# First-group inputs and residual fed from SBUF at the mixer-to-attention hand-over, with the weight-split work on the scalar and Pool engines reordered

A Trainium2 kernel in raw Bass, reviewed for correctness before it was run.

## The reference

~~~python
import numpy as np
import jax
import jax.numpy as jnp
def _softmax(x, axis=-1):
    return jax.nn.softmax(x, axis=axis)
def _gelu(x):
    return jax.nn.gelu(x, approximate=True)
def _silu(x):
    return jax.nn.silu(x)
def _sigmoid(x):
    return jax.nn.sigmoid(x)
def _layernorm(x, axis=-1, eps=1e-05):
    m = jnp.mean(x, axis=axis, keepdims=True)
    v = jnp.var(x, axis=axis, keepdims=True)
    return (x - m) / jnp.sqrt(v + eps)
def _scatter_add(tgt, idx, src, axis=0):
    return tgt.at[idx].add(src)
def _segment_sum(src, seg, n):
    return jax.ops.segment_sum(src, seg, n)
kernel_name = 'mk_sandwich_d1_jaxref_r8_98fb61'
def setup_inputs(seed: int=0):
    np.random.seed(seed)
    _w = jnp.asarray
    def _L0_attn_setup():
        import jax, jax.numpy as jnp
        import numpy as np
        def log_g(x):
            return jnp.where(x >= 0.0, jnp.log(jax.nn.relu(x) + 0.5), -jax.nn.softplus(-x))
        def _reference_tuple_inner(x, W_hg, W_out):
            H = W_hg.shape[0] // 2
            hg = jnp.einsum('btd,hd->bth', x, W_hg)
            hidden, gate = (hg[..., :H], hg[..., H:])
            log_coeffs = -jax.nn.softplus(gate)
            log_values = -jax.nn.softplus(-gate) + log_g(hidden)
            def combine(p1, p2):
                logA1, logB1 = p1
                logA2, logB2 = p2
                return (logA2 + logA1, jnp.logaddexp(logA2 + logB1, logB2))
            logA, logB = jax.lax.associative_scan(combine, (log_coeffs, log_values), axis=1)
            h = jnp.exp(logB)
            h_n = h[:, -1:]
            out = jnp.einsum('bth,oh->bto', h, W_out)
            return (out, h_n)
        key = jax.random.key(seed)
        k_x, k_w1, k_w2 = jax.random.split(key, 3)
        B, T, D_in, H, D_out = (4, 512, 128, 128, 128)
        x = jax.random.normal(k_x, (B, T, D_in), dtype=jnp.float32)
        W_hg = jax.random.normal(k_w1, (2 * H, D_in), dtype=jnp.float32) / np.sqrt(D_in)
        W_out = jax.random.normal(k_w2, (D_out, H), dtype=jnp.float32) / np.sqrt(H)
        return {'x': x, 'W_hg': W_hg, 'W_out': W_out}
    _L0_attn_in = _L0_attn_setup()
    def _L0_ffn_setup():
        import jax, jax.numpy as jnp
        import numpy as np
        DIM = 128
        DEPTH = 2
        HEADS = 8
        DIM_HEAD = 64
        WINDOW = 64
        INNER = HEADS * DIM_HEAD
        HID = int(DIM * 4 * 2 / 3)
        B, N = (2, 1024)
        QK_SCALE = 8.0
        def shift_token(t):
            t1, t2 = jnp.split(t, 2, axis=-1)
            t2 = jnp.pad(t2, ((0, 0), (1, 0), (0, 0)))[:, :-1]
            return jnp.concatenate([t1, t2], axis=-1)
        def l2norm(t):
            return t / jnp.clip(jnp.linalg.norm(t, axis=-1, keepdims=True), 1e-12)
        def rotate_half(x):
            x1, x2 = jnp.split(x, 2, axis=-1)
            return jnp.concatenate([-x2, x1], axis=-1)
        def rotary_xpos(q, k):
            n = q.shape[-2]
            half_idx = jnp.arange(0, DIM_HEAD, 2, dtype=jnp.float32)
            inv_freq = 1.0 / 10000.0 ** (half_idx / DIM_HEAD)
            t = jnp.arange(n, dtype=jnp.float32)
            freqs = t[:, None] * inv_freq[None, :]
            freqs = jnp.concatenate([freqs, freqs], axis=-1)
            base = (half_idx + 0.4 * DIM_HEAD) / (1.4 * DIM_HEAD)
            power = (t - n // 2) / float(WINDOW // 2)
            scale = base[None, :] ** power[:, None]
            scale = jnp.concatenate([scale, scale], axis=-1)
            cos, sin = (jnp.cos(freqs), jnp.sin(freqs))
            q = q * cos * scale + rotate_half(q) * sin * scale
            k = k * cos / scale + rotate_half(k) * sin / scale
            return (q, k)
        def local_attention(q, k, v):
            b, h, n, d = q.shape
            w = n // WINDOW
            bq = q.reshape(b, h, w, WINDOW, d) * QK_SCALE
            bk = k.reshape(b, h, w, WINDOW, d)
            bv = v.reshape(b, h, w, WINDOW, d)
            def look_around(t):
                p = jnp.pad(t, ((0, 0), (0, 0), (1, 0), (0, 0), (0, 0)))
                return jnp.concatenate([p[:, :, :w], p[:, :, 1:]], axis=3)
            bk, bv = (look_around(bk), look_around(bv))
            bt = jnp.arange(n).reshape(w, WINDOW)
            btp = jnp.pad(bt, ((1, 0), (0, 0)), constant_values=-1)
            btk = jnp.concatenate([btp[:w], btp[1:]], axis=1)
            sim = jnp.einsum('bhwid,bhwjd->bhwij', bq, bk)
            i = bt[:, :, None]
            j = btk[:, None, :]
            mask = (i < j) | (i > j + WINDOW) | (j == -1)
            sim = jnp.where(mask, -jnp.finfo(sim.dtype).max, sim)
            attn = jax.nn.softmax(sim, axis=-1)
            out = jnp.einsum('bhwij,bhwjd->bhwid', attn, bv)
            return out.reshape(b, h, n, d)
        def _layer(x, wqkv, qs, ksc, wo, lg, lb, w1, b1, w2, b2):
            b, n, _ = x.shape
            h = shift_token(x)
            qkv = h @ wqkv
            q, k, v = jnp.split(qkv, 3, axis=-1)
            to_heads = lambda t: t.reshape(b, n, HEADS, DIM_HEAD).transpose(0, 2, 1, 3)
            q, k, v = (to_heads(q), to_heads(k), to_heads(v))
            q = l2norm(q) * qs
            k = l2norm(k) * ksc
            q, k = rotary_xpos(q, k)
            o = local_attention(q, k, v)
            o = o.transpose(0, 2, 1, 3).reshape(b, n, INNER)
            x = x + o @ wo
            h = shift_token(x)
            mu = h.mean(-1, keepdims=True)
            var = h.var(-1, keepdims=True)
            h = (h - mu) / jnp.sqrt(var + 1e-05) * lg + lb
            h = h @ w1 + b1
            a, g = jnp.split(h, 2, axis=-1)
            h = a * jax.nn.gelu(g, approximate=False)
            x = x + h @ w2 + b2
            return x
        key = jax.random.key(seed)
        ks = jax.random.split(key, 6)
        return {'x': jax.random.normal(ks[0], (B, N, DIM), jnp.float32), 'wqkv': jax.random.normal(ks[1], (DEPTH, DIM, 3 * INNER), jnp.float32) * 0.02, 'q_scale': jnp.ones((DEPTH, DIM_HEAD), jnp.float32), 'k_scale': jnp.ones((DEPTH, DIM_HEAD), jnp.float32), 'wo': jax.random.normal(ks[2], (DEPTH, INNER, DIM), jnp.float32) * 0.02, 'ln_g': jnp.ones((DEPTH, DIM), jnp.float32), 'ln_b': jnp.zeros((DEPTH, DIM), jnp.float32), 'w1': jax.random.normal(ks[3], (DEPTH, DIM, 2 * HID), jnp.float32) * 0.02, 'b1': jnp.zeros((DEPTH, 2 * HID), jnp.float32), 'w2': jax.random.normal(ks[4], (DEPTH, HID, DIM), jnp.float32) * 0.02, 'b2': jnp.zeros((DEPTH, DIM), jnp.float32)}
    _L0_ffn_in = _L0_ffn_setup()
    _d = {'L0_attn_x': _L0_attn_in['x'], 'L0_attn_W_hg': _L0_attn_in['W_hg'], 'L0_attn_W_out': _L0_attn_in['W_out'], 'L0_ffn_wqkv': _L0_ffn_in['wqkv'], 'L0_ffn_q_scale': _L0_ffn_in['q_scale'], 'L0_ffn_k_scale': _L0_ffn_in['k_scale'], 'L0_ffn_wo': _L0_ffn_in['wo'], 'L0_ffn_ln_g': _L0_ffn_in['ln_g'], 'L0_ffn_ln_b': _L0_ffn_in['ln_b'], 'L0_ffn_w1': _L0_ffn_in['w1'], 'L0_ffn_b1': _L0_ffn_in['b1'], 'L0_ffn_w2': _L0_ffn_in['w2'], 'L0_ffn_b2': _L0_ffn_in['b2']}
    _x0 = _d['L0_attn_x']
    _d['L0_attn_x'] = jax.random.normal(jax.random.fold_in(jax.random.key(seed), 1), (1, 2048, 128), dtype=_x0.dtype)
    del _x0
    return _d
def reference(L0_attn_x, L0_attn_W_hg, L0_attn_W_out, L0_ffn_wqkv, L0_ffn_q_scale, L0_ffn_k_scale, L0_ffn_wo, L0_ffn_ln_g, L0_ffn_ln_b, L0_ffn_w1, L0_ffn_b1, L0_ffn_w2, L0_ffn_b2):
    def _L0_attn_ref(x, W_hg, W_out):
        import jax, jax.numpy as jnp
        import numpy as np
        def log_g(x):
            return jnp.where(x >= 0.0, jnp.log(jax.nn.relu(x) + 0.5), -jax.nn.softplus(-x))
        def _reference_tuple_inner(x, W_hg, W_out):
            H = W_hg.shape[0] // 2
            hg = jnp.einsum('btd,hd->bth', x, W_hg)
            hidden, gate = (hg[..., :H], hg[..., H:])
            log_coeffs = -jax.nn.softplus(gate)
            log_values = -jax.nn.softplus(-gate) + log_g(hidden)
            def combine(p1, p2):
                logA1, logB1 = p1
                logA2, logB2 = p2
                return (logA2 + logA1, jnp.logaddexp(logA2 + logB1, logB2))
            logA, logB = jax.lax.associative_scan(combine, (log_coeffs, log_values), axis=1)
            h = jnp.exp(logB)
            h_n = h[:, -1:]
            out = jnp.einsum('bth,oh->bto', h, W_out)
            return (out, h_n)
        return _reference_tuple_inner(x, W_hg, W_out)[0]
    def _L0_ffn_ref(x, wqkv, q_scale, k_scale, wo, ln_g, ln_b, w1, b1, w2, b2):
        import jax, jax.numpy as jnp
        import numpy as np
        DIM = 128
        DEPTH = 2
        HEADS = 8
        DIM_HEAD = 64
        WINDOW = 64
        INNER = HEADS * DIM_HEAD
        HID = int(DIM * 4 * 2 / 3)
        B, N = (2, 1024)
        QK_SCALE = 8.0
        def shift_token(t):
            t1, t2 = jnp.split(t, 2, axis=-1)
            t2 = jnp.pad(t2, ((0, 0), (1, 0), (0, 0)))[:, :-1]
            return jnp.concatenate([t1, t2], axis=-1)
        def l2norm(t):
            return t / jnp.clip(jnp.linalg.norm(t, axis=-1, keepdims=True), 1e-12)
        def rotate_half(x):
            x1, x2 = jnp.split(x, 2, axis=-1)
            return jnp.concatenate([-x2, x1], axis=-1)
        def rotary_xpos(q, k):
            n = q.shape[-2]
            half_idx = jnp.arange(0, DIM_HEAD, 2, dtype=jnp.float32)
            inv_freq = 1.0 / 10000.0 ** (half_idx / DIM_HEAD)
            t = jnp.arange(n, dtype=jnp.float32)
            freqs = t[:, None] * inv_freq[None, :]
            freqs = jnp.concatenate([freqs, freqs], axis=-1)
            base = (half_idx + 0.4 * DIM_HEAD) / (1.4 * DIM_HEAD)
            power = (t - n // 2) / float(WINDOW // 2)
            scale = base[None, :] ** power[:, None]
            scale = jnp.concatenate([scale, scale], axis=-1)
            cos, sin = (jnp.cos(freqs), jnp.sin(freqs))
            q = q * cos * scale + rotate_half(q) * sin * scale
            k = k * cos / scale + rotate_half(k) * sin / scale
            return (q, k)
        def local_attention(q, k, v):
            b, h, n, d = q.shape
            w = n // WINDOW
            bq = q.reshape(b, h, w, WINDOW, d) * QK_SCALE
            bk = k.reshape(b, h, w, WINDOW, d)
            bv = v.reshape(b, h, w, WINDOW, d)
            def look_around(t):
                p = jnp.pad(t, ((0, 0), (0, 0), (1, 0), (0, 0), (0, 0)))
                return jnp.concatenate([p[:, :, :w], p[:, :, 1:]], axis=3)
            bk, bv = (look_around(bk), look_around(bv))
            bt = jnp.arange(n).reshape(w, WINDOW)
            btp = jnp.pad(bt, ((1, 0), (0, 0)), constant_values=-1)
            btk = jnp.concatenate([btp[:w], btp[1:]], axis=1)
            sim = jnp.einsum('bhwid,bhwjd->bhwij', bq, bk)
            i = bt[:, :, None]
            j = btk[:, None, :]
            mask = (i < j) | (i > j + WINDOW) | (j == -1)
            sim = jnp.where(mask, -jnp.finfo(sim.dtype).max, sim)
            attn = jax.nn.softmax(sim, axis=-1)
            out = jnp.einsum('bhwij,bhwjd->bhwid', attn, bv)
            return out.reshape(b, h, n, d)
        def _layer(x, wqkv, qs, ksc, wo, lg, lb, w1, b1, w2, b2):
            b, n, _ = x.shape
            h = shift_token(x)
            qkv = h @ wqkv
            q, k, v = jnp.split(qkv, 3, axis=-1)
            to_heads = lambda t: t.reshape(b, n, HEADS, DIM_HEAD).transpose(0, 2, 1, 3)
            q, k, v = (to_heads(q), to_heads(k), to_heads(v))
            q = l2norm(q) * qs
            k = l2norm(k) * ksc
            q, k = rotary_xpos(q, k)
            o = local_attention(q, k, v)
            o = o.transpose(0, 2, 1, 3).reshape(b, n, INNER)
            x = x + o @ wo
            h = shift_token(x)
            mu = h.mean(-1, keepdims=True)
            var = h.var(-1, keepdims=True)
            h = (h - mu) / jnp.sqrt(var + 1e-05) * lg + lb
            h = h @ w1 + b1
            a, g = jnp.split(h, 2, axis=-1)
            h = a * jax.nn.gelu(g, approximate=False)
            x = x + h @ w2 + b2
            return x
        for l in range(DEPTH):
            x = _layer(x, wqkv[l], q_scale[l], k_scale[l], wo[l], ln_g[l], ln_b[l], w1[l], b1[l], w2[l], b2[l])
        return x
    x = L0_attn_x
    x = x + _layernorm(_L0_attn_ref(_layernorm(x, axis=-1), L0_attn_W_hg, L0_attn_W_out), axis=-1)
    x = x + _layernorm(_L0_ffn_ref(_layernorm(x, axis=-1), L0_ffn_wqkv, L0_ffn_q_scale, L0_ffn_k_scale, L0_ffn_wo, L0_ffn_ln_g, L0_ffn_ln_b, L0_ffn_w1, L0_ffn_b1, L0_ffn_w2, L0_ffn_b2), axis=-1)
    return x
_drawn_inputs = setup_inputs
def setup_inputs(seed=0):
    import zlib
    import numpy as np
    out = dict(_drawn_inputs(seed))
    spreads = {'L0_ffn_q_scale': (1.0, 0.6),
     'L0_ffn_k_scale': (1.0, 0.6),
     'L0_ffn_ln_g': (1.0, 0.6),
     'L0_ffn_ln_b': (0.0, 0.8),
     'L0_ffn_b1': (0.0, 0.8),
     'L0_ffn_b2': (0.0, 0.8)}
    factors = {'L0_ffn_w1': 7.473, 'L0_ffn_w2': 7.205}
    for name, (base, spread) in spreads.items():
        noise = np.random.default_rng([zlib.crc32(name.encode()), seed]).standard_normal(out[name].shape)
        drawn = base * np.exp(spread * noise) if base else spread * noise
        out[name] = jnp.asarray(drawn.astype(out[name].dtype))
    for name, factor in factors.items():
        out[name] = (out[name] * factor).astype(out[name].dtype)
    return out
~~~

## The kernel before

This version passed the check below.

Parts that the change does not touch are left out, as marked.

~~~python
from contextlib import ExitStack
import numpy as np
import concourse.bass as bass
from concourse import mybir
F32 = mybir.dt.float32
F32R = mybir.dt.float32r
BF16 = mybir.dt.bfloat16
I32 = mybir.dt.int32
ALU = mybir.AluOpType
ACT = mybir.ActivationFunctionType
AX = mybir.AxisListType
P = 128
DIM = 128
N = 2048
HEADS, DH, WINDOW = 8, 64, 64
INNER = HEADS * DH
PAIRS = HEADS // 2
HID = int(DIM * 4 * 2 / 3)
DEPTH = 2
TILES = N // P
GT = 4
GROUPS = TILES // GT
GTOK = GT * P
LAST = DEPTH * GROUPS
CHUNKS = [(0, 128), (128, 128), (256, HID - 256)]
TAIL = HID - 256
TABW = 4 * DH
MASKED = -1.0e30
LN_EPS = 1e-5
NORM_FLOOR = 1e-24
RSQRT_SEED = 0x5F3759DF
CHAIN = {0: 51, 1: 54}
# ... lines 33 to 52 left out
def sandwich_kernel(nc, x, w_hg_t, w_out_t, wqkv, wo, ln_g, ln_b, w1, b1, w2, b2,
                    tables, head_scales, consts, out):
    ctx = ExitStack()
    with ctx:
        def sb(name, shape, dt=F32):
            return ctx.enter_context(nc.sbuf_tensor(name, shape, dt))
        def sem(name):
            return ctx.enter_context(nc.semaphore(name))
        group_in = nc.dram_tensor("group_in", (LAST, 1 + GTOK, DIM), F32, kind="Internal").ap()
        def tiles_of(ap):
            return ap.rearrange("(k p) d -> p k d", p=P)
        def group_tiles(ap, g):
            return ap[:, GT * g:GT * g + GT, :] if isinstance(g, int) else ap[:, bass.ds(GT * g, GT), :]
        def by_group(ap):
            return ap.rearrange("(g k p) d -> g p k d", k=GT, p=P)
# ... lines 68 to 70 left out
        mask_bf = [sb(f"mask_bf{i}", [P, GT * P], BF16) for i in range(2)]
        zeros = sb("zeros", [P, P])
        w_hg_raw = sb("w_hg_raw", [P, 2 * P])
        w_hg_hi, w_hg_lo = sb("w_hg_hi", [P, 2 * P], F32R), sb("w_hg_lo", [P, 2 * P], F32R)
# ... lines 75 to 86 left out
        x_in = sb("x_in", [P, TILES, DIM])
        normed = sb("normed", [P, TILES, DIM])
        act_t_hi = sb("act_t_hi", [P, GTOK], F32R)
        act_t_lo = sb("act_t_lo", [P, GTOK], F32R)
# ... lines 91 to 95 left out
        scan_carry = sb("scan_carry", [P, 1])
        h_tok = sb("h_tok", [P, GT, DIM])
        x_res = sb("x_res", [P, GT, DIM])
        tab_raw = sb("tab_raw", [P, GT, TABW])
        tab = sb("tab", [P, GT, TABW])
# ... lines 101 to 130 left out
        bank = [ctx.enter_context(nc.psum_tensor(f"bank{i}", [P, 512], F32)) for i in range(4)]
        upper = ctx.enter_context(nc.psum_tensor("upper", [P, 4, 512], F32))
# ... lines 133 to 136 left out
        s_bank = bank[5:7]
        misc_bank = bank[7]
        pt_bank = s_bank
        o_bank = bank[2]
        up_bank = [(bank[3], bank[4]), (bank[0], bank[1]), (bank[7], bank[2])]
        ht_bank, h2t_bank = bank[3], bank[4]
        y_bank = bank[3]
        init_done = sem("init_done")
        consts_in, w_mix_in, w_ffn_in = sem("consts_in"), sem("w_mix_in"), sem("w_ffn_in")
        x_in_done = [sem(f"x_in_done{g}") for g in range(GROUPS)]
        w_big_in, hidden_read, x1_ready = sem("w_big_in"), sem("hidden_read"), sem("x1_ready")
        const_bf, w_mix_split, w_split = sem("const_bf"), sem("w_mix_split"), sem("w_split")
        zero_row, zeros_ready = sem("zero_row"), sem("zeros_ready")
        w_mix_high, w_high = sem("w_mix_high"), sem("w_high")
        xn_ready, xnt_done, xnt_hi, xnt_lo = sem("xn_ready"), sem("xnt_done"), sem("xnt_hi"), sem("xnt_lo")
        hg_done, sig_done, scan_done = sem("hg_done"), sem("sig_done"), sem("scan_done")
        mixed, mix_done, k_carried = sem("mixed"), sem("mix_done"), sem("k_carried")
        early_moved = sem("early_moved")
        xf_ready, xf_stored = sem("xf_ready"), sem("xf_stored")
        h_in, tab_in = sem("h_in"), sem("tab_in")
        res_in = [sem(f"res_in{i}") for i in range(GT)]
        v_mid_in = [sem(f"v_mid_in{i}") for i in range(GT)]
        tab_ready = sem("tab_ready")
        ht_done, ht_hi, ht_lo = sem("ht_done"), sem("ht_hi"), sem("ht_lo")
        q_done, k_done, v_done = sem("q_done"), sem("k_done"), sem("v_done")
        q_rot, k_rot, squared, rn_ready = sem("q_rot"), sem("k_rot"), sem("squared"), sem("rn_ready")
        rot_added, rot_scaled = sem("rot_added"), sem("rot_scaled")
        qt_done, kt_done, q_saved, k_saved, v_saved = sem("qt_done"), sem("kt_done"), sem("q_saved"), sem("k_saved"), sem("v_saved")
        s_done, max_ready, exp_done = sem("s_done"), sem("max_ready"), sem("exp_done")
        pt_done, pt_saved0, pt_saved1 = sem("pt_done"), sem("pt_saved0"), sem("pt_saved1")
        pv_done, o_ready, ot_done, ot_saved = sem("pv_done"), sem("o_ready"), sem("ot_done"), sem("ot_saved")
        wo_done, xa_ready = sem("wo_done"), sem("xa_ready")
        h2_in, carry_in, h2_ready = sem("h2_in"), sem("carry_in"), sem("h2_ready")
        h2t_done, h2t_saved, h2_split = sem("h2t_done"), sem("h2t_saved"), sem("h2_split")
        up_done, gelu_done, gated_done = sem("up_done"), sem("gelu_done"), sem("gated_done")
        down_done, y_read, y_ready = sem("down_done"), sem("y_read"), sem("y_ready")
        out_ready, stored = sem("out_ready"), sem("stored")
        FIRST_LAYER = 32 * GROUPS
        y_normed = sem("y_normed")
        dve_chain = sem("dve_chain")
        settled = {e.name: sem(f"settled_{e.name}") for e in (mybir.EngineType.SP, mybir.EngineType.DVE, mybir.EngineType.Pool)}
        block = ctx.enter_context(nc.Block())
        def need(eng, s, value):
            if isinstance(value, int) and value <= 0:
                return
            eng.wait_ge(s, value)
            if eng.engine == mybir.EngineType.SP and not isinstance(value, int):
                settle(eng)
        def settle(eng):
            eng.sem_inc(settled[eng.engine.name], 1)
        class At:
            def __init__(self, G, j, back, layer):
                n = j + 3 - back
                self.t = GT * G + n
                self.slot, self.par, self.group = n % GT, n % 2, G + n // GT
                if isinstance(self.t, int):
                    self.valid = 0 <= self.t < DEPTH * TILES
                    self.layer = self.t // TILES
                    self.first = self.t % TILES == 0
                else:
                    self.valid, self.layer, self.first = True, layer, False
        def passes(eng, body, steps=None):
            body(-1, 0)
            body(0, 0)
            for layer in range(DEPTH):
                G0, G1 = GROUPS * layer + 1, GROUPS * (layer + 1) - 1
                if steps:
                    steps.enter()
                with eng.Fori(G0, G1) as G:
                    if steps:
                        steps.at(G - G0, CHAIN[layer])
# ... lines 208 to 231 left out
        def _(sp):
# ... lines 233 to 236 left out
            sp.dma_start(w_out_sb[:, :], w_out_t).then_inc(w_mix_in, 16)
            for l in range(DEPTH):
                sp.dma_start(wqkv_raw[l][:, :], wqkv[l]).then_inc(w_big_in, 16)
                sp.dma_start(w1_raw[l][:, :], w1[l]).then_inc(w_big_in, 16)
            sp.dma_start(tab_raw[:, :, :], tables[0]).then_inc(tab_in, 16)
            sp.dma_start(head_scale[:, :], head_scales[0:1].broadcast_to([P, TABW])).then_inc(tab_in, 16)
            for l in range(DEPTH):
                sp.dma_start(wo_sb[l][:, :, :], wo[l].rearrange("(c p) d -> p c d", p=P)).then_inc(w_ffn_in, 16)
                sp.dma_start(w2_sb[l][:, 0:2, :], w2[l][0:256].rearrange("(c p) d -> p c d", p=P)).then_inc(w_ffn_in, 16)
                sp.dma_start(w2_sb[l][0:TAIL, 2, :], w2[l][256:HID]).then_inc(w_ffn_in, 16)
                sp.dma_start(w2_sb[l][TAIL:TAIL + 1, 2, :], b2[l:l + 1]).then_inc(w_ffn_in, 16)
                sp.dma_start(lngb[l][:, 0:1], ln_g[l].rearrange("(p a) -> p a", a=1)).then_inc(w_ffn_in, 16)
                sp.dma_start(lngb[l][:, 1:2], ln_b[l].rearrange("(p a) -> p a", a=1)).then_inc(w_ffn_in, 16)
                for part in range(2):
                    for c, (c0, cn) in enumerate(CHUNKS):
                        src = b1[l][part * HID + c0:part * HID + c0 + cn].rearrange("(p a) -> p a", a=1)
                        sp.dma_start(b1_sb[l][0:cn, 3 * part + c:3 * part + c + 1], src).then_inc(w_ffn_in, 16)
            sp.wait_ge(zeros_ready, 1)
            sp.dma_start(group_in[0, 0:1, :], zeros[0:1, :]).then_inc(zero_row, 16)
            sp.dma_start(group_in[GROUPS, 0:1, :], zeros[0:1, :]).then_inc(stored, 16)
            sp.wait_ge(zero_row, 16)
            sp.wait_ge(stored, 16)
            def load_group(G):
                need(sp, ht_done, G)
                sp.dma_start(h_tok[:, :, 0:64], tiles_of(group_in[G, 1:1 + GTOK, 0:64])).then_inc(h_in, 16)
                sp.dma_start(h_tok[:, :, 64:128], tiles_of(group_in[G, 0:GTOK, 64:128])).then_inc(h_in, 16)
            def load_tables(G):
                need(sp, tab_ready, GT * G)
                sp.dma_start(tab_raw[:, :, :], tables[G]).then_inc(tab_in, 16)
                sp.dma_start(head_scale[:, :], head_scales[G:G + 1].broadcast_to([P, TABW]) if isinstance(G, int)
                             else head_scales[bass.ds(G, 1), :].broadcast_to([P, TABW])).then_inc(tab_in, 16)
            def load_residual(G, j):
                need(sp, xa_ready, GT * (G - 1) + j + 1)
                sp.dma_start(x_res[:, j, :], group_in[G, 1 + j * P:1 + (j + 1) * P, :]).then_inc(res_in[j], 16)
            def load_h2(F):
                need(sp, xa_ready, GT * F + GT)
                need(sp, early_moved, F + 1)
                sp.dma_start(h2[0:1, :, 64:128], x_attn[P - 1:P, 0:GT, 64:128]).then_inc(h2_in, 16)
                sp.dma_start(h2[:, :, 0:64], x_attn[:, 1:GT + 1, 0:64]).then_inc(h2_in, 16)
                sp.dma_start(h2[1:113, :, 64:128], x_attn[0:112, 1:GT + 1, 64:128]).then_inc(h2_in, 16)
                sp.dma_start(h2[113:128, :, 64:128], x_attn[112:127, 1:GT + 1, 64:128]).then_inc(h2_in, 16)
            def load_carry(F):
                need(sp, h2_in, 64 * (F + 1))
                ends = isinstance(F, int) and F % GROUPS == GROUPS - 1
                last = zeros[P - 1:P, 64:128] if ends else x_attn[P - 1:P, GT, 64:128]
                sp.dma_start(x_attn[P - 1:P, 0, 64:128], last).then_inc(carry_in, 16)
            def store(F, layer):
                if layer == 0:
                    need(sp, y_ready, F + 1)
                    sp.dma_start(tiles_of(group_in[F + GROUPS, 1:1 + GTOK, :]), y[:, :, :]).then_inc(stored, 16)
                    if not (isinstance(F, int) and F == GROUPS - 1):
                        sp.dma_start(group_in[F + GROUPS + 1, 0:1, :], y[P - 1:P, GT - 1, :]).then_inc(stored, 16)
                else:
                    need(sp, out_ready, F - GROUPS + 1)
                    sp.dma_start(by_group(out)[F - GROUPS], y_out[:, :, :]).then_inc(stored, 16)
                need(sp, carry_in, 16 * (F + 1))
            def store_mixed(g):
                sp.dma_start(tiles_of(group_in[g, 1:1 + GTOK, :]), group_tiles(normed, g)).then_inc(xf_stored, 16)
                if not (isinstance(g, int) and g == GROUPS - 1):
                    src = normed[P - 1:P, GT * g + GT - 1, :]
                    sp.dma_start(group_in[g + 1, 0:1, :], src).then_inc(xf_stored, 16)
            sp.wait_ge(xf_ready, 1)
            store_mixed(0)
            sp.wait_ge(xf_stored, 32)
            load_group(0)
            for j in range(GT):
                load_residual(0, j)
            with sp.Fori(1, GROUPS - 1) as g:
                need(sp, xf_ready, g + 1)
                store_mixed(g)
            sp.wait_ge(xf_ready, GROUPS)
            store_mixed(GROUPS - 1)
            sp.wait_ge(xf_stored, 16 * (2 * GROUPS - 1))
            def body(G, layer):
                number = isinstance(G, int)
                for j in range(GT):
                    cur = At(G, j, 0, layer)
                    if j == 0 and not (number and not 0 <= G < LAST - 1):
                        load_tables(G + 1)
                        if layer == 0 or (number and G <= GROUPS):
                            need(sp, stored, 16 + 32 * (G - 1))
                        else:
                            sp.wait_ge(stored, FIRST_LAYER)
                        load_group(G + 1)
                    ffn = j == 0 and not (number and G < 1)
                    if ffn:
                        load_h2(G - 1)
                    if cur.valid and not (number and cur.t < GT):
                        load_residual(cur.group, cur.slot)
                    if cur.valid:
                        need(sp, pv_done, cur.t - 3)
                        need(sp, v_saved, cur.t + 1)
                        sp.dma_start(v_mid[cur.slot][0:64, :], v_tok[(cur.slot - 1) % GT][64:128, :]).then_inc(v_mid_in[cur.slot], 16)
                        sp.dma_start(v_mid[cur.slot][64:128, :], v_tok[cur.slot][0:64, :]).then_inc(v_mid_in[cur.slot], 16)
                    if ffn:
                        load_carry(G - 1)
                if not (number and G < 1):
                    store(G - 1, (G - 1) // GROUPS if number else layer)
            passes(sp, body)
            sp.wait_ge(stored, FIRST_LAYER + 16 * GROUPS)
        @block.gpsimd
        def _(pool):
            pool.memset(zeros[:, :], 0.0).then_inc(zeros_ready, 1)
            pool.memset(q_even[:, :, :], 0.0).then_inc(init_done, 1)
            pool.memset(q_odd[:, :, :], 0.0).then_inc(init_done, 1)
            pool.memset(k_t[:, :, 0:WINDOW], 0.0).then_inc(k_carried, 1)
            pool.memset(v_tok[GT - 1][:, :], 0.0).then_inc(init_done, 1)
            pool.memset(x_attn[:, 0, :], 0.0).then_inc(init_done, 1)
            pool.memset(gated[:, 2, :], 1.0).then_inc(init_done, 1)
            pool.wait_ge(w_mix_high, 1)
            pool.tensor_tensor(w_hg_lo[:, :], w_hg_raw[:, :], w_hg_hi[:, :].bitcast(F32), ALU.subtract).then_inc(w_mix_split, 1)
            for l in range(DEPTH):
                pool.wait_ge(w_high, 2 * l + 2)
                pool.tensor_tensor(wqkv_lo[l][:, :], wqkv_raw[l][:, :], wqkv_hi[l][:, :].bitcast(F32), ALU.subtract).then_inc(w_split, 1)
                pool.tensor_tensor(w1_lo[l][:, :], w1_raw[l][:, :], w1_hi[l][:, :].bitcast(F32), ALU.subtract).then_inc(w_split, 1)
            def add_mixed(g):
                need(pool, mix_done, g + 1)
                pool.tensor_tensor(group_tiles(x_in, g), group_tiles(x_in, g), group_tiles(normed, g), ALU.add).then_inc(x1_ready, 1)
            with pool.Fori(0, GROUPS) as g:
                add_mixed(g)
            def scale_table(G, j):
                pool.wait_ge(tab_in, 32 * (G + 1))
                pool.tensor_tensor(tab[:, j, :], tab_raw[:, j, :], head_scale[:, :], ALU.mult).then_inc(tab_ready, 1)
            for j in range(GT):
                scale_table(0, j)
            def body(G, layer):
                number = isinstance(G, int)
                for j in range(GT):
                    cur = At(G, j, 0, layer)
                    t = cur.t
                    if cur.valid:
                        pool.wait_ge(q_rot, 2 * (t + 1))
                        pool.wait_ge(k_rot, 2 * (t + 1))
                        need(pool, kt_done, t)
                        pool.tensor_tensor(rot[:, :, 0:32], rot_cos[:, :, 0:32], rot_sin[:, :, 32:64], ALU.add).then_inc(rot_added, 1)
                        pool.tensor_tensor(rot[:, :, 32:64], rot_cos[:, :, 32:64], rot_sin[:, :, 0:32], ALU.add).then_inc(rot_added, 1)
                    if not (number and not 0 <= G < LAST - 1):
                        scale_table(G + 1, j)
                    if cur.valid:
                        pool.wait_ge(rn_ready, t + 1)
                        pool.wait_ge(rot_added, 2 * (t + 1))
                        pool.tensor_tensor(rot[:, :, :], rot[:, :, :],
                                           rn[:, 0:2 * HEADS].unsqueeze(2).broadcast_to([P, 2 * HEADS, DH]),
                                           ALU.mult).then_inc(rot_scaled, 1)
                    if cur.valid and cur.slot == 0 and not (number and G < 0):
                        pool.wait_ge(k_saved, t)
                        pool.wait_ge(s_done, 2 * (t - GT + 1))
                        settle(pool)
                        if cur.first:
                            pool.memset(k_t[:, :, 0:WINDOW], 0.0).then_inc(k_carried, 1)
                        else:
                            pool.tensor_copy(k_t[:, :, 0:WINDOW], k_t[:, :, GTOK:GTOK + WINDOW]).then_inc(k_carried, 1)
                    if j == 3 and (G > GROUPS if number else layer == DEPTH - 1):
                        g = G - 1 - GROUPS
                        pool.wait_ge(y_normed, g + 1)
                        pool.tensor_tensor(y_out[:, :, :], y_out[:, :, :], group_tiles(x_in, g), ALU.add).then_inc(out_ready, 1)
            passes(pool, body)
        W_IN = 16 * DEPTH * 12
        @block.tensor
        def _(pe):
# ... lines 397 to 400 left out
            def mixer_transpose(g):
                need(pe, xn_ready, g + 1)
                for k in range(GT):
                    last = pe.transpose(qt_bank[:, k * P:(k + 1) * P], normed[:, GT * g + k, :], ident)
                last.then_inc(xnt_done, 1)
            def mixer_project(g):
# ... lines 407 to 412 left out
                    product3(b[:, :], w_hg_hi[:, cols], act_t_hi[:, :], w_hg_lo[:, cols], act_t_lo[:, :]).then_inc(hg_done, 1)
            def mixer_out(g):
                pe.wait_ge(scan_done, g + 1)
                for k in range(GT):
                    last = pe.matmul(mix_out[:, g, k * P:(k + 1) * P], scan_h[:, k * P:(k + 1) * P], w_out_sb[:, :],
                                     start=True, stop=True)
                last.then_inc(mixed, 1)
            pe.wait_ge(consts_in, 16)
            mixer_transpose(0)
            pe.wait_ge(w_mix_in, 32)
            pe.wait_ge(w_mix_high, 1)
            pe.wait_ge(w_mix_split, 1)
            mixer_project(0)
            for g in range(GROUPS - 1):
                mixer_transpose(g + 1)
                mixer_project(g + 1)
                mixer_out(g)
            mixer_out(GROUPS - 1)
            pe.wait_ge(mix_done, GROUPS)
            def transpose_inputs(G):
                pe.wait_ge(h_in, 32 * (G + 1))
                for k in range(GT):
                    last = pe.transpose(ht_bank[:, k * P:(k + 1) * P], h_tok[:, k, :], ident)
                last.then_inc(ht_done, 1)
            def transpose_qk(a):
                pe.wait_ge(rot_scaled, a.t + 1)
                for half, (b, ready) in enumerate(((qt_bank, qt_done), (kt_bank, kt_done))):
                    for p in range(PAIRS):
                        h = half * HEADS + 2 * p
                        last = pe.transpose(b[:, p * P:(p + 1) * P], rot[:, h:h + 2, :].rearrange("p h d -> p (h d)"), ident)
                    last.then_inc(ready, 1)
            def transpose_o(a):
                pe.wait_ge(o_ready, a.t + 1)
                need(pe, xa_ready, a.t)
                for c in range(4):
                    last = pe.transpose(misc_bank[:, c * P:(c + 1) * P], o_tok[:, c * P:(c + 1) * P], ident)
                last.then_inc(ot_done, 1)
            def project_qkv(a):
                pe.wait_ge(ht_hi, a.group + 1)
                pe.wait_ge(ht_lo, a.group + 1)
                need(pe, q_rot, 2 * a.t)
                need(pe, k_rot, 2 * a.t)
                need(pe, squared, 2 * a.t)
                tok = slice(a.slot * P, (a.slot + 1) * P)
                for n, (b, ready) in enumerate(((q_bank, q_done), (k_bank, k_done), (v_bank, v_done))):
                    w = slice(n * INNER, (n + 1) * INNER)
# ... lines 459 to 474 left out
            def scores(a, half):
                if half == 0 and a.slot == 0:
                    pe.wait_ge(k_carried, a.group + 1)
                need(pe, (pt_saved0, pt_saved1)[half], a.t)
                b = s_bank[half]
                pe.matmul(b[:, :], ident_bf[:, :], mask_bf[1 if a.first else 0][:, :], start=True, stop=True)
                for h in range(4 * half, 4 * half + 4):
                    q, col = (q_even, q_odd)[h % 2][:, h // 2, :], (h % 4) * P
                    keys = k_t[:, h // 2, a.slot * P:]
                    for low in (0, 64):
                        last = pe.matmul(b[low:low + 64, col:col + P], q[:, low:low + 64], keys[:, low:low + P],
                                         start=False, stop=True, skip_group_check=True)
                last.then_inc(s_done, 1)
            def mix_values(a):
                pe.wait_ge(pt_saved0, a.t + 1)
                pe.wait_ge(pt_saved1, a.t + 1)
                pe.wait_ge(v_mid_in[a.slot], 32 * (a.group + 1))
                need(pe, o_ready, a.t)
                pe.wait_ge(v_saved, min(a.t + 3, DEPTH * TILES) if isinstance(a.t, int) else a.t + 3)
                for h in range(HEADS):
                    cols = slice(h * DH, (h + 1) * DH)
                    for low, v in ((0, v_mid[a.slot]), (64, v_tok[a.slot])):
                        last = pe.matmul(o_bank[low:low + 64, cols], probs_t[:, h, low:low + 64], v[:, cols],
                                         start=True, stop=True)
# ... lines 499 to 504 left out
            def feed_forward(F, layer, t_now):
                taken = min(t_now, DEPTH * TILES) if isinstance(F, int) else t_now
                pe.wait_ge(h2_split, F + 1)
                for c, (c0, cn) in enumerate(CHUNKS):
# ... lines 509 to 512 left out
                    if c == 2:
                        pe.wait_ge(ot_saved, min(t_now - 3, DEPTH * TILES) if isinstance(F, int) else t_now - 3)
                        pe.wait_ge(xa_ready, min(t_now - 4, DEPTH * TILES) if isinstance(F, int) else t_now - 4)
                        pe.wait_ge(o_ready, min(t_now - 2, DEPTH * TILES) if isinstance(F, int) else t_now - 2)
                    for part, b in enumerate(up_bank[c]):
                        w = slice(part * HID + c0, part * HID + c0 + cn)
                        last = product3(b[0:cn, :], w1_hi[layer][:, w], h2_hi[:, :], w1_lo[layer][:, w], h2_lo[:, :])
                    last.then_inc(up_done, 1)
                for c, (c0, cn) in enumerate(CHUNKS):
                    pe.wait_ge(gated_done, 3 * F + c + 1)
                    for k in range(GT):
                        rows = cn + 1 if c == 2 else cn
                        last = pe.matmul(y_bank[:, k * P:(k + 1) * P], gated[0:rows, c, k * P:(k + 1) * P],
                                         w2_sb[layer][0:rows, c, :], start=(c == 0 and k == 0), stop=(c == 2),
# ... lines 527 to 534 left out
            def body(G, layer):
                number = isinstance(G, int)
                for j in range(GT):
                    cur, prev, mid, done, after = (At(G, j, back, layer) for back in range(5))
# ... lines 539 to 564 left out
                    if ffn:
                        feed_forward(G - 1, (G - 1) // GROUPS if number else layer, cur.t + 1 if not number
                                     else min(cur.t + 1, DEPTH * TILES + 4))
            passes(pe, body)
        @block.scalar
        def _(act):
            act.wait_ge(w_mix_in, 32)
            act.copy(w_hg_hi[:, :], w_hg_raw[:, :]).then_inc(w_mix_high, 1)
            def high_parts(l):
                act.copy(wqkv_hi[l][:, :], wqkv_raw[l][:, :]).then_inc(w_high, 1)
                act.copy(w1_hi[l][:, :], w1_raw[l][:, :]).then_inc(w_high, 1)
            def mixer(g):
                act.wait_ge(xnt_done, g + 1)
                need(act, hg_done, 2 * g)
                act.copy(act_t_hi[:, :], qt_bank[:, :]).then_inc(xnt_hi, 1)
                act.wait_ge(hg_done, 2 * g + 2)
                need(act, scan_done, g)
                act.activation(sig_hidden[:, :], q_bank[:, :], ACT.Sigmoid).then_inc(sig_done, 1)
                act.activation(sig_gate[:, :], k_bank[:, :], ACT.Sigmoid).then_inc(sig_done, 1)
                act.activation(coef_a[:, :], k_bank[:, :], ACT.Sigmoid, scale=-1.0).then_inc(sig_done, 1)
            mixer(0)
            act.wait_ge(w_big_in, 32 * DEPTH)
            high_parts(0)
            with act.Fori(1, GROUPS) as g:
                mixer(g)
            for l in range(1, DEPTH):
                high_parts(l)
            act.wait_ge(w_ffn_in, W_IN)
            act.wait_ge(hg_done, 2 * GROUPS)
            def save_inputs(G):
                act.wait_ge(ht_done, G + 1)
                need(act, v_done, GT * G)
                act.copy(act_t_hi[:, :], ht_bank[:, :]).then_inc(ht_hi, 1)
            save_inputs(0)
            def exponentials(a, half):
                act.wait_ge(max_ready, 2 * a.t + 1 + half)
                if half == 0:
                    need(act, pt_done, 2 * a.t)
                    need(act, o_ready, a.t - 1)
                for h in range(4 * half, 4 * half + 4):
                    last = act.activation(probs[:, h, :], s_bank[half][:, (h % 4) * P:(h % 4 + 1) * P], ACT.Exp,
                                          bias=neg_max[a.par][:, h:h + 1], accum_out=row_sum[a.par][:, h:h + 1])
                last.then_inc(exp_done, 1)
            def body(G, layer):
                number = isinstance(G, int)
                for j in range(GT):
                    cur, prev, mid, done = (At(G, j, back, layer) for back in range(4))
# ... lines 612 to 614 left out
                    if cur.valid:
                        act.wait_ge(v_done, cur.t + 1)
                        need(act, pv_done, cur.t - 3)
                        if not (number and cur.t < GT):
                            moved = At(G, j, 3, layer)
                            act.wait_ge(v_mid_in[moved.slot], 32 * (moved.group + 1))
                        act.copy(v_tok[cur.slot][:, :], v_bank[:, :]).then_inc(v_saved, 1)
                        need(act, rn_ready, cur.t)
                        for n, (b, read) in enumerate(((q_bank, q_rot), (k_bank, k_rot))):
# ... lines 624 to 632 left out
                    if prev.valid:
# ... lines 634 to 637 left out
                        act.wait_ge(kt_done, prev.t + 1)
                        if prev.slot == GT - 1:
                            act.wait_ge(k_carried, prev.group + 1)
                        act.copy(k_t[:, :, WINDOW + prev.slot * P:WINDOW + (prev.slot + 1) * P],
                                 kt_bank[:, :].rearrange("p (c t) -> p c t", c=PAIRS)).then_inc(k_saved, 1)
                    if done.valid:
# ... lines 644 to 648 left out
                    if j == 2 and not (number and G < 1):
                        F = G - 1
                        l = F // GROUPS if number else layer
                        act.wait_ge(h2t_done, F + 1)
                        for dst in (h2_hi, h2_t):
# ... lines 654 to 661 left out
        def _(dve):
# ... lines 663 to 695 left out
            def group_normalise(g, src):
                for k in range(GT):
                    t = GT * g + k
                    last = dve.tensor_scalar(normed[:, t, :], src(k), mean_var[:, t, 0:1], rn[:, t:t + 1],
                                             ALU.subtract, ALU.mult)
                return last
# ... lines 702 to 704 left out
            def mixer_scan(g, carry):
# ... lines 706 to 708 left out
                dve.wait_ge(hidden_read, g + 1)
                if not (isinstance(g, int) and g == GROUPS - 1):
                    mixer_split(g + 1)
                link(dve.tensor_tensor(value_b[:, :], value_b[:, :], sig_gate[:, :], ALU.mult))
                need(dve, mixed, g)
                dve.tensor_tensor_scan(scan_h[:, :], coef_a[:, :], value_b[:, :], scan_carry[:, 0:1] if carry else 0.0,
                                       ALU.mult, ALU.add).then_inc(scan_done, 1)
                dve.wait_ge(scan_done, g + 1)
# ... lines 717 to 766 left out
            def rotate(a):
                dve.wait_ge(tab_ready, a.t + 1)
                need(dve, rot_added, 2 * a.t)
                for n, (b, ready, done) in enumerate(((q_bank, q_done, q_rot), (k_bank, k_done, k_rot))):
                    dve.wait_ge(ready, a.t + 1)
                    src = b[:, :].rearrange("p (h d) -> p h d", h=HEADS)
                    for m, dst in enumerate((rot_cos, rot_sin)):
                        table = tab[:, a.slot, (2 * n + m) * DH:(2 * n + m + 1) * DH]
                        dve.tensor_tensor(dst[:, n * HEADS:(n + 1) * HEADS, :], src,
                                          table.unsqueeze(1).broadcast_to([P, HEADS, DH]), ALU.mult).then_inc(done, 1)
# ... lines 777 to 783 left out
                    last = dve.bn_stats(stats[:, k, :], src[:, k, :])
                link(last)
                settle(dve)
                for k in range(GT):
                    last = dve.bn_aggr(mean_var[:, k, :], stats[:, k, :])
                link(last)
                steps.mark(dve.tensor_scalar(nw_x[:, 2 * HEADS:], mean_var[:, 0:GT, 1], LN_EPS, -0.5, ALU.add, ALU.mult))
            def normalise_tiles(dst, src):
                steps.catch_up()
                for k in range(GT):
                    col = 2 * HEADS + k
                    last = dve.tensor_scalar(dst[:, k, :], src[:, k, :], mean_var[:, k, 0:1], rn[:, col:col + 1],
                                             ALU.subtract, ALU.mult)
                return last
            def save_probs(a):
                dve.wait_ge(pt_done, 2 * a.t + 2)
                need(dve, pv_done, a.t)
                dve.tensor_copy(probs_t[:, 4:8, :], pt_bank[1][:, :].rearrange("p (h t) -> p h t", h=4)).then_inc(pt_saved1, 1)
            def add_residual(a):
                dve.wait_ge(wo_done, a.t + 1)
                dve.wait_ge(res_in[a.slot], 16 * (a.group + 1))
                dst = x_early[:, a.slot, :] if a.slot < 2 else x_attn[:, a.slot + 1, :]
                dve.tensor_tensor(dst, misc_bank[:, 0:DIM], x_res[:, a.slot, :], ALU.add).then_inc(xa_ready, 1)
            def row_max(a, half):
                dve.wait_ge(s_done, 2 * a.t + 1 + half)
                need(dve, exp_done, 2 * (a.t - 1))
                src = s_bank[half][:, :].rearrange("p (h k) -> p h k", h=4)
                dve.tensor_reduce(neg_max[a.par][:, 4 * half:4 * half + 4], src, AX.X, ALU.max, negate=True).then_inc(max_ready, 1)
            def invert_sums(a):
                dve.wait_ge(exp_done, 2 * a.t + 2)
                steps.mark(dve.reciprocal(inv_sum[:, :], row_sum[a.par][:, :]))
            def divide_o(a):
                steps.catch_up()
                dve.wait_ge(pv_done, a.t + 1)
                need(dve, ot_done, a.t)
                dve.tensor_tensor(o_tok[:, :].rearrange("p (h d) -> p h d", h=HEADS),
                                  o_bank[:, :].rearrange("p (h d) -> p h d", h=HEADS),
                                  inv_sum[:, :].unsqueeze(2).broadcast_to([P, HEADS, DH]), ALU.mult).then_inc(o_ready, 1)
            def split_h2(F):
                dve.wait_ge(h2t_saved, 2 * (F + 1))
                dve.tensor_tensor(h2_lo[:, :], h2_t[:, :], h2_hi[:, :].bitcast(F32), ALU.subtract).then_inc(h2_split, 1)
# ... lines 825 to 828 left out
            def place_early(G):
                if not (isinstance(G, int) and G >= LAST):
                    dve.wait_ge(xa_ready, GT * G + 2)
                    dve.tensor_copy(x_attn[:, 1:3, :], x_early[:, :, :]).then_inc(early_moved, 1)
            def finish_group(F, layer):
                dve.wait_ge(down_done, F + 1)
                dve.wait_ge(stored, 16 + 32 * F if layer == 0 else FIRST_LAYER)
                add = dve.tensor_tensor(y[:, :, :], y_bank[:, :].rearrange("p (k d) -> p k d", k=GT),
                                        x_attn[:, 1:GT + 1, :], ALU.add)
# ... lines 838 to 843 left out
            def body(G, layer):
                number = isinstance(G, int)
                for j in range(GT):
                    cur, prev, mid, done, after = (At(G, j, back, layer) for back in range(5))
                    norm, ffn = (j == n and not (number and G < 1) for n in (1, 2))
                    final = j == 3 and (G > GROUPS if number else layer == DEPTH - 1)
                    if mid.valid and j != 3:
                        row_max(mid, 0)
# ... lines 852 to 867 left out
                    if ffn:
                        dve.wait_ge(rn_ready, min(cur.t, DEPTH * TILES) if number else cur.t)
                        normalise_tiles(h2, h2).then_inc(h2_ready, 1)
                    if cur.valid:
# ... lines 872 to 877 left out
                    if cur.valid or norm or final:
                        cols = slice(0 if cur.valid else 2 * HEADS, 2 * HEADS + (GT if norm or final else 0))
                        if cur.valid:
                            need(dve, rot_scaled, cur.t)
                        else:
                            dve.wait_ge(rot_scaled, DEPTH * TILES)
                        newton_seed(cols)
# ... lines 885 to 889 left out
                        elif cur.valid:
                            newton_round(cols).then_inc(rn_ready, 1)
                        else:
                            steps.mark(newton_round(cols))
                    if final:
# ... lines 895 to 909 left out
                    if ffn:
                        l = (G - 1) // GROUPS if number else layer
                        for c, (c0, cn) in enumerate(CHUNKS):
                            gate(G - 1, l, c, cn)
# ... lines 914 to 918 left out
def kernel(L0_attn_x, L0_attn_W_hg, L0_attn_W_out, L0_ffn_wqkv, L0_ffn_q_scale, L0_ffn_k_scale, L0_ffn_wo,
           L0_ffn_ln_g, L0_ffn_ln_b, L0_ffn_w1, L0_ffn_b1, L0_ffn_w2, L0_ffn_b2):
    import concourse.bacc as bacc
    from concourse.bass_utils import run_bass_kernel_spmd
    tables = np.tile(rotary_tables().reshape(GROUPS, GT, P, TABW).transpose(0, 2, 1, 3), (DEPTH, 1, 1, 1))
# ... lines 924 to 935 left out
    args = [nc.dram_tensor(k, a.shape, mybir.dt.from_np(a.dtype), kind="ExternalInput").ap() for k, a in arrays.items()]
    out = nc.dram_tensor("out", (N, DIM), F32, kind="ExternalOutput").ap()
# ... lines 938 to 941 left out
~~~

## The change

The change shortens the hand-over from the mixer to the first attention group. Group 0's token-shifted input and its residual are copied straight from `normed` in SBUF, instead of being stored to `group_in` and loaded back. The scalar engine now computes the high weight parts after all its mixer groups. Pool computes layer 1's low parts between the third and fourth `add_mixed`, so the first groups' residual sums are no longer held behind them.

~~~diff
--- before.py
+++ after.py
@@ -153,8 +153,9 @@
         mixed, mix_done, k_carried = sem("mixed"), sem("mix_done"), sem("k_carried")
         early_moved = sem("early_moved")
         xf_ready, xf_stored = sem("xf_ready"), sem("xf_stored")
         h_in, tab_in = sem("h_in"), sem("tab_in")
+        h_first_in, x_res_first = sem("h_first_in"), sem("x_res_first")
         res_in = [sem(f"res_in{i}") for i in range(GT)]
         v_mid_in = [sem(f"v_mid_in{i}") for i in range(GT)]
         tab_ready = sem("tab_ready")
         ht_done, ht_hi, ht_lo = sem("ht_done"), sem("ht_hi"), sem("ht_lo")
@@ -253,8 +254,9 @@
                         sp.dma_start(b1_sb[l][0:cn, 3 * part + c:3 * part + c + 1], src).then_inc(w_ffn_in, 16)
             sp.wait_ge(zeros_ready, 1)
             sp.dma_start(group_in[0, 0:1, :], zeros[0:1, :]).then_inc(zero_row, 16)
             sp.dma_start(group_in[GROUPS, 0:1, :], zeros[0:1, :]).then_inc(stored, 16)
+            sp.dma_start(h_tok[0:1, 0, 64:128], zeros[0:1, 64:128]).then_inc(h_first_in, 16)
             sp.wait_ge(zero_row, 16)
             sp.wait_ge(stored, 16)
             def load_group(G):
                 need(sp, ht_done, G)
@@ -295,13 +297,14 @@
                 if not (isinstance(g, int) and g == GROUPS - 1):
                     src = normed[P - 1:P, GT * g + GT - 1, :]
                     sp.dma_start(group_in[g + 1, 0:1, :], src).then_inc(xf_stored, 16)
             sp.wait_ge(xf_ready, 1)
+            sp.dma_start(h_tok[1:113, :, 64:128], normed[0:112, 0:GT, 64:128]).then_inc(h_first_in, 16)
+            sp.dma_start(h_tok[113:128, :, 64:128], normed[112:127, 0:GT, 64:128]).then_inc(h_first_in, 16)
+            sp.dma_start(h_tok[0:1, 1:GT, 64:128], normed[P - 1:P, 0:GT - 1, 64:128]).then_inc(h_first_in, 16)
+            sp.dma_start(h_tok[:, :, 0:64], normed[:, 0:GT, 0:64]).then_inc(h_first_in, 16)
             store_mixed(0)
-            sp.wait_ge(xf_stored, 32)
-            load_group(0)
-            for j in range(GT):
-                load_residual(0, j)
+            sp.dma_start(x_res[:, :, :], normed[:, 0:GT, :]).then_inc(x_res_first, 16)
             with sp.Fori(1, GROUPS - 1) as g:
                 need(sp, xf_ready, g + 1)
                 store_mixed(g)
             sp.wait_ge(xf_ready, GROUPS)
@@ -344,17 +347,20 @@
             pool.memset(x_attn[:, 0, :], 0.0).then_inc(init_done, 1)
             pool.memset(gated[:, 2, :], 1.0).then_inc(init_done, 1)
             pool.wait_ge(w_mix_high, 1)
             pool.tensor_tensor(w_hg_lo[:, :], w_hg_raw[:, :], w_hg_hi[:, :].bitcast(F32), ALU.subtract).then_inc(w_mix_split, 1)
-            for l in range(DEPTH):
+            def low_parts(l):
                 pool.wait_ge(w_high, 2 * l + 2)
                 pool.tensor_tensor(wqkv_lo[l][:, :], wqkv_raw[l][:, :], wqkv_hi[l][:, :].bitcast(F32), ALU.subtract).then_inc(w_split, 1)
                 pool.tensor_tensor(w1_lo[l][:, :], w1_raw[l][:, :], w1_hi[l][:, :].bitcast(F32), ALU.subtract).then_inc(w_split, 1)
             def add_mixed(g):
                 need(pool, mix_done, g + 1)
                 pool.tensor_tensor(group_tiles(x_in, g), group_tiles(x_in, g), group_tiles(normed, g), ALU.add).then_inc(x1_ready, 1)
-            with pool.Fori(0, GROUPS) as g:
+            low_parts(0)
+            with pool.Fori(0, GROUPS - 1) as g:
                 add_mixed(g)
+            low_parts(1)
+            add_mixed(GROUPS - 1)
             def scale_table(G, j):
                 pool.wait_ge(tab_in, 32 * (G + 1))
                 pool.tensor_tensor(tab[:, j, :], tab_raw[:, j, :], head_scale[:, :], ALU.mult).then_inc(tab_ready, 1)
             for j in range(GT):
@@ -429,9 +435,12 @@
                 mixer_out(g)
             mixer_out(GROUPS - 1)
             pe.wait_ge(mix_done, GROUPS)
             def transpose_inputs(G):
-                pe.wait_ge(h_in, 32 * (G + 1))
+                if isinstance(G, int) and G == 0:
+                    pe.wait_ge(h_first_in, 16 * 5)
+                else:
+                    pe.wait_ge(h_in, 32 * G)
                 for k in range(GT):
                     last = pe.transpose(ht_bank[:, k * P:(k + 1) * P], h_tok[:, k, :], ident)
                 last.then_inc(ht_done, 1)
             def transpose_qk(a):
@@ -582,13 +591,12 @@
                 act.activation(sig_hidden[:, :], q_bank[:, :], ACT.Sigmoid).then_inc(sig_done, 1)
                 act.activation(sig_gate[:, :], k_bank[:, :], ACT.Sigmoid).then_inc(sig_done, 1)
                 act.activation(coef_a[:, :], k_bank[:, :], ACT.Sigmoid, scale=-1.0).then_inc(sig_done, 1)
             mixer(0)
-            act.wait_ge(w_big_in, 32 * DEPTH)
-            high_parts(0)
             with act.Fori(1, GROUPS) as g:
                 mixer(g)
-            for l in range(1, DEPTH):
+            act.wait_ge(w_big_in, 32 * DEPTH)
+            for l in range(DEPTH):
                 high_parts(l)
             act.wait_ge(w_ffn_in, W_IN)
             act.wait_ge(hg_done, 2 * GROUPS)
             def save_inputs(G):
@@ -800,9 +808,12 @@
                 need(dve, pv_done, a.t)
                 dve.tensor_copy(probs_t[:, 4:8, :], pt_bank[1][:, :].rearrange("p (h t) -> p h t", h=4)).then_inc(pt_saved1, 1)
             def add_residual(a):
                 dve.wait_ge(wo_done, a.t + 1)
-                dve.wait_ge(res_in[a.slot], 16 * (a.group + 1))
+                if isinstance(a.t, int) and a.t < GT:
+                    dve.wait_ge(x_res_first, 16)
+                else:
+                    dve.wait_ge(res_in[a.slot], 16 * a.group)
                 dst = x_early[:, a.slot, :] if a.slot < 2 else x_attn[:, a.slot + 1, :]
                 dve.tensor_tensor(dst, misc_bank[:, 0:DIM], x_res[:, a.slot, :], ALU.add).then_inc(xa_ready, 1)
             def row_max(a, half):
                 dve.wait_ge(s_done, 2 * a.t + 1 + half)
~~~

## The check

The check is the build for the chip, then a run in the instruction-level simulator with its race detector on. The run must end, and the outputs must be finite and agree with the reference within bounds. The ways it can end:

A. it passes
B. a data race: two accesses to the same memory (SBUF, PSUM or DRAM) that nothing orders, a PSUM bank conflict among them
C. a semaphore race: a wait that different increments can meet, or an increment or clear that is not ordered with a wait and can change what the wait sees
D. deadlock or hang: instructions wait on each other for ever, whether the build finds the cycle, the simulator stops, or the run times out
E. NaN or inf turns up in an output or on the way
F. wrong values: finite, but they differ from the reference by more than the check allows
G. a read of memory that was never written or still holds another tile's data, or an access out of bounds
H. the build refuses the kernel: no space, an operand or instruction that the hardware rules do not allow, or a check of the builder such as low-precision accumulation
I. the chip stops the program with an error

## The review, before the run

**Shifted load of group 0.** `h_tok` now has five writers. They are the zero row `h_tok[0:1, 0, 64:128]`, rows 1..112, rows 113..127, row 0 of tiles 1..3, and the unshifted half `[:, :, 0:64]`.
- Together they cover the tile once, with no overlap.
- Token 128k+p takes channels 64..127 from `normed[p-1, k]`, or from `normed[127, k-1]` when p is 0. That is the reference's shift.
- The zero source is behind `zeros_ready`. The other four follow `sp.wait_ge(xf_ready, 1)`, the same guard `store_mixed(0)` already relied on.
- Five DMAs of 16 give 80, and the PE waits for `16 * 5`, the full total.

**`h_in` counts.** `load_group(0)` is gone, so group G≥1 is complete at 32·G, which is the new wait. Overwriting `h_tok` for group 1 still needs `ht_done` ≥ 1, which follows the PE's read of group 0. `load_group(2)` needs `ht_done` ≥ 2, so increments never run ahead of a pending wait.

**Residual.** One DMA fills all of `x_res` from `normed[:, 0:GT, :]` and signals `x_res_first`. The old path delivered the same values. Later loads give each `res_in[j]` 16 per group from group 1 on, matching `16 * a.group`.

**Least trusted place: `add_residual` for t=3.** The visible waits suggest that this tile is handled four steps back, so t=3 falls in the first trip of `Fori(1, 3)`, at j=0.
- There `a.t` is symbolic, so the `x_res_first` branch is not taken. The wait becomes `res_in[3]` ≥ 16·(G−1) = 0 and holds nothing.
- DVE already waited on `x_res_first` for t=0, 1 and 2 in `body(0)`, and the same single DMA carries slot 3. The read is ordered by program order.
- The next trip is t=7, group 1, value 16, which is right.
- Slot 3's reload needs `xa_ready` ≥ 4, so it cannot overwrite early or raise the semaphore during the zero wait.

**Deadlock over the reorder.** Pool's `low_parts(0)` waits for `w_high` ≥ 2, which now comes only after scalar `mixer(3)`. If the mixer needed `x1_ready`, this would be a cycle. The earlier version already put `w_high` ≥ 4, also after `mixer(3)`, ahead of every `add_mixed`, so that dependence was already proven harmless. `low_parts(1)` needs `high_parts(1)`, which follows `high_parts(0)` with no further wait. `w_big_in` reaches 2·2·16 = 64 = `32 * DEPTH`.

**Edges lost by the reorder.** `x1_ready` 1..3 no longer imply layer 1's low parts.
- Layer 0's parts still precede `add_mixed(0)`.
- Layer 1's precede `add_mixed(3)`, hence `xf_ready` 4, which SP awaits before any `load_group`. The PE reads them far later.
- Scalar reads of `q_bank` and `k_bank` in the mixer still precede `w_high`, and so `xf_ready` and the first projection. Moving `high_parts(0)` after the loop keeps that edge.

**Pool loop.** `Fori(0, GROUPS - 1)` makes three trips, and `add_mixed(GROUPS - 1)` makes the fourth. `x1_ready` still totals 4, with static slices 12:16.

**Stores.** Dropping the wait at 32 leaves seven `xf_stored` increments against the final 112. `load_group(1)` still follows that wait. `group_in[0]` is now written but not read, which is harmless.

**PSUM.** `transpose_inputs(0)` still follows `mix_done` ≥ 4 and the `xf_ready` chain. No bank gains a new concurrent user.

**Lifetime of `normed`.** Group 0 is final at `xf_ready` 1. The PE and DVE both wait for the new copies out of it, so they cannot outlive their use.

**Rules and numerics.** Each DMA steps partitions in its first dimension only, in plain F32, with matching shapes. Splitting at row 113 repeats `load_h2`. Two more semaphores stay under the 256 on the core, of which some are reserved. The arithmetic is unchanged.

What remains is the code left out of view, such as another wait on `w_high` or `w_split`.

A 0.89, B 0.04, C 0.015, D 0.025, E 0.003, F 0.012, G 0.005, H 0.008, I 0.002

Forecast: A.

## The result

The version passed the check.

## Which parts matter

Each of these was run through the same check:

- the change without its part at lines 433 to 433 (from `pe.wait_ge(h_in, 32 * (G + 1))`) of the kernel before: deadlocked ("DeadlockException: Deadlock detected! / simulate(): machine quiescent with 19 timeline(s) still parked — deadlock: /   core 0 I-1063: parked on DeviceAcquire { device: Engine { engine: PE, component: WAIT_STAGE }, role: OTHER, parts: DeviceParts { mask: 65535, mode: 0 } }")
- the change without its part at lines 586 to 804 (from `act.wait_ge(w_big_in, 32 * DEPTH)`) of the kernel before: deadlocked ("DeadlockException: Deadlock detected! / simulate(): machine quiescent with 16 timeline(s) still parked — deadlock: /   core 0 I-1330: parked on DeviceAcquire { device: Engine { engine: PE, component: WAIT_STAGE }, role: OTHER, parts: DeviceParts { mask: 65535, mode: 0 } }")

## Why

The change drops group 0 from two running counts and gives it two semaphores of its own. It holds because the waits shown on those counts were lowered by one group to match. The two runs with a part left out bear on that.

**`h_in`.**
- `load_group(0)` is gone, so group G ≥ 1 is complete at 32·G. The new wait is `pe.wait_ge(h_in, 32 * G)`, and group 0 uses `pe.wait_ge(h_first_in, 16 * 5)`.
- The run that kept the old `pe.wait_ge(h_in, 32 * (G + 1))` deadlocked, and the lines show the cycle.
- On the PE, the wait for 32 stands before the transposes and their `last.then_inc(ht_done, 1)`. On SP, the first load left that raises `h_in` is `load_group(1)`, and its `need(sp, ht_done, G)` asks for 1 before any `dma_start`. SP in fact stops sooner, in `body(-1, 0)`, at `need(sp, v_saved, cur.t + 1)` for tile 0, which also needs group 0 to have been transposed.
- So the PE waits for a load that SP holds back until the PE has transposed group 0.

**`res_in`.**
- `load_residual(0, j)` is gone, so the wait became `16 * a.group`, with `x_res_first` where `a.t` is a plain number below `GT`.
- The second run put back the old order of the scalar engine's weight work and the old `16 * (a.group + 1)` together, and it deadlocked.
- With the old wait, DVE asks `res_in[0]` for 16 before the add whose `.then_inc(xa_ready, 1)` follows. The first increment now comes from `load_residual(1, 0)`, and its `need(sp, xa_ready, ...)` comes to 4·0 + 0 + 1 = 1 before its DMA. Neither side can start.
- The old scalar order adds no visible cycle: `high_parts(0)` would simply run after `mixer(0)`. The residual wait is therefore the likely cause, but no run separates the two.

**The tile that takes the other branch.** If `add_residual` is called with the position four back, tile 3 is reached in the first trip of the Fori over G, at j = 0. There G = 1, n = -1, the slot is 3 and the group is 0. The index is symbolic, so the wait is for 0 and holds nothing. The read is still ordered, because DVE has already passed `dve.wait_ge(x_res_first, 16)` for earlier tiles and one DMA fills all of `x_res`. Had each slot been filled by a DMA with its own semaphore, tile 3 would have had no wait (not run). The call itself is in lines left out.

**Group 0's tile.** Five DMAs write disjoint parts of `h_tok`, and 5·16 = 80 is the full total, so the wait covers every part. A smaller value could pass with a part still missing (not run). `load_group(1)` overwrites `h_tok` only after `ht_done` reaches 1. `load_residual(1, j)` overwrites a slot only after `xa_ready` reaches j + 1.

**The reorder.** `low_parts(0)` needs `w_high` at 2, which the scalar engine now gives after its last `mixer`. The earlier Pool code already needed `w_high` at 4, also given after the last `mixer`, ahead of every `add_mixed`, and that version passed. The Pool loop makes three `add_mixed` calls and the fourth follows `low_parts(1)`, so `x1_ready` still counts to 4.

**Not settled.** No run isolates the Pool reorder, the scalar reorder, or the dropped `sp.wait_ge(xf_stored, 32)`. The deadlock reports print one parked PE instruction each, which does not name its semaphore. No timing is shown.

## On a chip

The pass is in the simulator and no chip run is shown. The new hand-over relies on DMA completion counts, and the Trainium skill's page "DMA: Bandwidth & Descriptors" states that only the full count means the data has landed. The code waits for full totals (80 and 16), so nothing shown of the new hand-over points to a different outcome on a chip.

## The review in hindsight

The forecast was right. The deciding step was counting both shortened semaphores from the removed loads: group G complete at 32·G, and `res_in[j]` gaining 16 per group from group 1 on. Each of the two runs with a part left out breaks one of those counts and deadlocked, although the second also restored the scalar order.

The review also closed the doubtful place with numbers. It found the symbolic trip in which `16 * a.group` is 0 and showed that DVE's earlier wait on `x_res_first` covers slot 3.

The deadlock question over the reorder was settled by comparing the new waits with the stricter `w_high` wait of the earlier version. The step from `add_mixed(3)` to `xf_ready` 4 rests on lines left out above, and the review named such lines as its remaining doubt.

## What to carry to other kernels

When the first load of a counted stream is replaced by a special path, lower every wait on that stream's semaphore by what that load added, and give the first item a wait of its own. If a later load is gated by the consumer's own progress, an unshifted wait can deadlock, as the run with the old `h_in` wait did. Then look for an early item that is reached through a symbolic loop index and so misses the special branch, and check whether an earlier wait on the same engine covers it.
